# A change to a kernel

A Trainium2 kernel in raw Bass. Each change is traced through the code before it is run; then its result is given, and at the end why.

## The inputs

The reference program's inputs, by name, type and shape:

~~~text
L0_attn_a_x: float32 [8, 512, 128]
L0_attn_a_Wq: float32 [128, 128]
L0_attn_a_bq: float32 [128]
L0_attn_a_Wk: float32 [128, 128]
L0_attn_a_bk: float32 [128]
L0_attn_a_Wv: float32 [128, 128]
L0_attn_a_bv: float32 [128]
L0_attn_a_Wo: float32 [128, 128]
L0_attn_a_bo: float32 [128]
L0_attn_a_rel_emb: float32 [32, 16]
L0_attn_b_Wq: float32 [128, 128]
L0_attn_b_bq: float32 [128]
L0_attn_b_Wk: float32 [128, 128]
L0_attn_b_bk: float32 [128]
L0_attn_b_Wv: float32 [128, 128]
L0_attn_b_bv: float32 [128]
L0_attn_b_Wp: float32 [128, 128]
L0_attn_b_bp: float32 [128]
L0_ffn_gate_w: float32 [128, 8]
L0_ffn_gate_b: float32 [8]
L0_ffn_w1: float32 [8, 128, 512]
L0_ffn_b1: float32 [8, 512]
L0_ffn_w2: float32 [8, 512, 128]
L0_ffn_b2: float32 [8, 128]
L0_ffn_ws1: float32 [128, 512]
L0_ffn_bs1: float32 [512]
L0_ffn_ws2: float32 [512, 128]
L0_ffn_bs2: float32 [128]
~~~

## The kernel

This version passes the check below. Parts that the changes do not touch are left out, as marked.

~~~python
from contextlib import ExitStack
import concourse.bass as bass
from concourse import mybir
F32 = mybir.dt.float32
F32R = mybir.dt.float32r
BF16 = mybir.dt.bfloat16
F16 = mybir.dt.float16
ALU = mybir.AluOpType
ACT = mybir.ActivationFunctionType
AX = mybir.AxisListType
P = 128
NB, SEQ, D = 8, 512, 128
KB = SEQ // P
NBLK = NB * KB
H, HD = 16, 8
HH = H // 2
# ... lines 17 to 20 left out
NV = 3 * P
EPS = 1e-5
# ... lines 23 to 38 left out
SLOTB = ROUTED * KB
TILES = ROUTED + NB
MID = NB * SEQ // 2
PW = SEQ + (SEQ - P) + P + (SEQ - 2 * P)
# ... lines 43 to 50 stand in the diff
        if clear:
            ctx.callback(self.clear)
    def clear(self):
        self.nc.clear_and_free_semaphores(self.sems)
        self.nc.all_engine_barrier()
    def sb(self, name, shape, dt=F32):
        return self.ctx.enter_context(self.nc.sbuf_tensor(f"{self.prefix}_{name}", shape, dt))
    def bank(self, name, dt=F32):
        return self.ctx.enter_context(self.nc.psum_tensor(f"{self.prefix}_{name}_ps", [P, 2048 // (4 if dt == F32 else 2)], dt))
    def sem(self, name):
        if self.sems is None:
            return self.ctx.enter_context(self.nc.semaphore(f"{self.prefix}_{name}"))
        self.sems.append(self.nc.alloc_semaphore(f"{self.prefix}_{name}"))
        return self.sems[-1]
def load_constants(nc, ctx, x, resid, ident, identb, half_power, loaded):
    c = Core(nc, ctx, "init")
    zeroed, made = c.sem("zeroed"), c.sem("made")
    block = ctx.enter_context(nc.Block())
    rows = x.rearrange("b (k p) d -> p (b k) d", p=P)
    @block.sync
    def _(sp):
        for sem, blocks in zip(loaded, (slice(0, KB), slice(KB, NBLK))):
            sp.dma_start(resid[:, blocks, :], rows[:, blocks, :]).then_inc(sem, 16)
    @block.gpsimd
    def _(pool):
        nc.gpsimd.memset(half_power[:], -0.5)
        nc.gpsimd.memset(ident[:], 0.0).then_inc(zeroed, 1)
        nc.gpsimd.memset(identb[:], 0.0).then_inc(zeroed, 1)
# ... lines 79 to 82 left out
class RelativeTables:
    COPIES = 16
    def __init__(self, nc, c, given, psum, room, identb):
        self.nc, self.identb = nc, identb
        self.rel_emb, self.onehot, self.corner, self.scratch = given
# ... lines 88 to 97 left out
    def load(self, sp):
        sp.dma_start(self.rel, self.rel_emb).then_inc(self.s["rel_loaded"], 16)
        sp.dma_start(self.hot, self.onehot.rearrange("t b n -> b t n")).then_inc(self.s["rel_loaded"], 16)
    def store(self, sp):
        sp.wait_ge(self.s["vec_ready"], 1)
        dst = self.scratch.rearrange("t h c n -> h t c n")
        for t in range(4):
            sp.dma_start(dst[:, t], self.parts[:, t, :].unsqueeze(1).broadcast_to([H, self.COPIES, NV])).then_inc(
                self.s["stored"], 16)
        sp.wait_ge(self.s["stored"], 64)
    def spread(self, sp, t, tile, first, count, at, width, sem):
        for a in range(count // self.COPIES):
            src = bass.AP(self.scratch.tensor, t * H * self.COPIES * NV + P - 1 - self.COPIES * a,
                          [[NV - 1, self.COPIES], [self.COPIES * NV, H], [1, width]])
            into = slice(first + self.COPIES * a, first + self.COPIES * (a + 1))
            sp.dma_start(tile[into, :, at:at + width], src).then_inc(self.s[sem], 16)
# ... lines 114 to 118 left out
    def load_corners(self, sp, q, k):
        for which, tile in enumerate((q, k)):
            sp.dma_start(tile[CORNER:CORNER + CORNERS, :, :],
                         self.corner[which].unsqueeze(1).broadcast_to([CORNERS, H, SEQ])).then_inc(self.s["corner_loaded"], 16)
    def corners_loaded(self, pe, par):
        pe.wait_ge(self.s["corner_loaded"], 32 * (par + 1))
    def zero_far(self, pool):
# ... lines 126 to 131 left out
        for t in range(3):
            at = slice(TILE * t, TILE * (t + 1))
            pool.wait_ge(self.s["spare_zeroed"], 2 + t)
            nc.gpsimd.tensor_copy(self.stack[at, :], self.identb[at, at]).then_inc(self.s["spare_zeroed"], 1)
# ... lines 136 to 175 left out
class CausalTables:
    def __init__(self, nc, c, identb):
        self.nc, self.identb = nc, identb
# ... lines 179 to 188 left out
    def zero_far(self, pool):
# ... lines 190 to 193 left out
        nc.gpsimd.affine_select(out=self.keymask[:], in_=self.keymask[:], compare_op=ALU.is_ge, fill=MASK, base=0,
                                pattern=[[1, P]], channel_multiplier=-1).then_inc(self.made, 1)
        nc.gpsimd.affine_select(out=self.rowmask[:, 3 * P:], in_=self.rowmask[:, 3 * P:], compare_op=ALU.is_ge,
                                fill=MASK, base=0, pattern=[[-1, P]], channel_multiplier=1).then_inc(self.made, 1)
    def rows_ready(self, eng):
        eng.wait_ge(self.made, 2)
    keys_ready = rows_ready
    def add_bias(self, bank, col, h, width):
        return self.nc.tensor.matmul(bank[:, col:col + P], self.identb[:], self.keymask[:], start=False, stop=True,
# ... lines 203 to 209 stand in the diff
        scale = 1.0 if relative else SCALE
        qs = [c.sb(f"qs{i}", [P, H, SEQ], BF16) for i in range(2)]
        ks = [c.sb(f"ks{i}", [P, H, SEQ], BF16) for i in range(2)]
        wt = {n: c.sb(n, [P, D]) for n in ("wq", "wk", "wv", "wo")}
# ... lines 214 to 217 left out
        meanvar = c.sb("meanvar", [P, KB, 2])
        var_eps = c.sb("var_eps", [P, KB])
        rstd = c.sb("rstd", [P, KB])
        xn = c.sb("xn", [P, KB, D])
        xnT = [c.sb(f"xnT{i}", [P, SEQ]) for i in range(2)]
        xh, xl = c.sb("xh", [P, SEQ], F32R), c.sb("xl", [P, SEQ], F32R)
        wh, wl = ({n: c.sb(n + m, [P, D], F32R) for n in ("wq", "wk")} for m in "hl")
        qk32 = [c.sb(f"qk32_{i}", [P, SEQ]) for i in range(2)]
        rest = [c.sb(f"rest{i}", [P, SEQ]) for i in range(2)]
        qkp = [c.sb(f"qkp{i}", [P, 3, SEQ], BF16) for i in range(2)]
# ... lines 228 to 237 left out
        if whole is not None:
            pair = c.sb("pair", [P, 2, HID])
        if pending is not None:
            yrows, slotu, share = pending
            yg = c.sb("yg", [P, NB, 2, KB, D])
        row_ps = [c.bank(f"row{i}") for i in range(3)]
        col_ps = [c.bank(f"col{i}") for i in range(3)]
# ... lines 245 to 251 stand in the diff
        s = {n: c.sem(n) for n in names}
        block = ctx.enter_context(nc.Block())
        SLOTS = [(1, "turn_ctx", 3, "old"), (2, "turn_out", 0, "old"), (3, "project", 0, "old"), (4, "turn_x", 0, "new2"),
                 (5, "turn_max", 1, "cur"), (6, "q", 0, "new2"), (7, "k", 0, "new2"), (8, "turn_ctx", 0, "cur"),
                 (9, "turn_ctx", 1, "cur"), (10, "v", 0, "new"), (11, "turn_max", 0, "new"), (13, "turn_ctx", 2, "cur")]
        def valid(b, which):
            n = {"old": b - 1, "cur": b, "new": b + 1, "new2": b + 2}[which]
            return 0 <= n < NB
        EARLY = 4
        def slot_in(b, u):
            return u[0] - EARLY * ((b < 0 and u[3] == "new2") or (b == NB - 1 and u[1:3] == ("turn_max", 1)))
        uses = {b: sorted((slot_in(b, u),) + u[1:] for u in SLOTS if valid(b, u[3])) for b in range(-2, NB + 1)}
        first_use, total = {}, 0
# ... lines 265 to 278 stand in the diff
                if u[0] == slot:
                    yield u, base + n
        def earlier(like, base, what, arg):
            before = uses[like - 1]
            at = [n for n, u in enumerate(before) if u[1:3] == (what, arg)][0]
            return base - len(before) + at
        def number_of(like, base, what, arg):
            return base + [n for n, u in enumerate(uses[like]) if u[1:3] == (what, arg)][0]
        def batch_of(b, which):
            return b + {"old": -1, "cur": 0, "new": 1, "new2": 2}[which]
        @block.sync
        def _(sp):
            tables.load(sp)
            for n in ("wq", "wk", "wv", "wo"):
                sp.dma_start(wt[n][:], w[n]).then_inc(s["w_loaded"], 16)
            sp.dma_start(bias_q[:], w["bq"].unsqueeze(1)).then_inc(s["w_loaded"], 16)
            sp.dma_start(bias_k[:], w["bk"].unsqueeze(1)).then_inc(s["w_loaded"], 16)
            sp.dma_start(bias_v[:], w["bv"].partition_broadcast(P)).then_inc(s["w_loaded"], 16)
            sp.dma_start(bias_o[:], w["bo"].partition_broadcast(P)).then_inc(s["w_loaded"], 16)
            def load_half(m, par, half):
                heads = slice(HH * half, HH * (half + 1))
                for which, (dst, runs) in enumerate(((qs[par], QRUNS), (ks[par], KRUNS))):
                    sp.wait_ge(s[f"{'qk'[which]}_written"], (m + 1) * 48)
                    t = 0
                    for first, stride, count in runs:
# ... lines 304 to 307 left out
                        sp.dma_start(dst[HD * t:HD * (t + count), heads, :], of).then_inc(s[f"half{half}_loaded{par}"], 16)
                        t += count
            def clear_max(par, half):
                sp.dma_start(qs[par][MROW:MROW + 3, HH * half:HH * (half + 1), :], zeros).then_inc(s[f"half{half}_loaded{par}"], 16)
            def load_max(number, par, half, stored):
                sp.wait_ge(s["m_stored"], stored)
                sp.dma_start(qs[par][MROW:MROW + 3, HH * half:HH * (half + 1), :],
                             maxima[half].rearrange("(a h) q -> a h q", a=3)).then_inc(s["m_loaded"], 16)
            def store_halves(n):
                sp.wait_ge(s["raw_low"], n + 1)
                sp.dma_start(wsplit[bass.ds(n, 1)].squeeze(0), pair[:]).then_inc(s["halves_stored"], 16)
            def next_weights(n, like, j):
                if whole is None or not 0 <= like < NB - 2:
# ... lines 321 to 324 left out
                sp.dma_start(pair[:, 1], whole[bass.ds(n, 1)].squeeze(0)).then_inc(s["raw_loaded"], 16)
            def step(b, like, base):
                par = like % 2
                if 0 <= like < NB:
                    load_max(number_of(like, base, "turn_max", 1), par, 1, b * 32 + 32)
                next_weights(b * SPLITS, like, 0)
                if 0 <= like + 2 < NB:
                    m = b + 2
                    for part in range(3):
                        for which in range(2):
                            sp.wait_ge(s[f"part_{'qk'[which]}"], m * 3 + part + 1)
# ... lines 336 to 342 stand in the diff
                        sp.dma_start(zeros, qs[0][0:3, 0:HH, :]).then_inc(s["zeros_stored"], 16)
                        sp.wait_ge(s["zeros_stored"], 16)
                    if like >= 0:
                        sp.wait_ge(s["col_full"], b * (3 * H) + 3 * HH)
                    clear_max(par, 0)
                    load_half(m, par, 0)
                    if like == -2:
                        tables.store(sp)
                        tables.spread_rows(sp)
                if 0 <= like < NB - 1:
                    load_max(number_of(like, base, "turn_max", 0), 1 - par, 0, b * 32 + 48)
                next_weights(b * SPLITS + 1, like, 1)
                if 0 <= like + 2 < NB:
                    if like >= 0:
                        sp.wait_ge(s["col_full"], b * (3 * H) + 3 * H)
                    clear_max(par, 1)
                    load_half(m, par, 1)
                next_weights(b * SPLITS + 2, like, 2)
                if whole is not None and like == NB - 2:
                    store_halves(2 * NE - 1)
                if like == -2:
# ... lines 364 to 370 stand in the diff
        @block.gpsimd
        def _(pool):
            def step(b, like, base):
                if whole is not None and like == NB - 2:
                    split_weights(b * SPLITS - 1)
                if like == -2:
# ... lines 377 to 391 stand in the diff
                        gather_rows(like + 3, 0, 1)
# ... lines 393 to 404 stand in the diff
                        ins = nc.gpsimd.tensor_tensor(resid[:, bass.ds(m * KB + k, 1), :].squeeze(1),
                                                      resid[:, bass.ds(m * KB + k, 1), :].squeeze(1),
                                                      bias_o[:], ALU.add)
                    ins.then_inc(s["bias_added"], 1)
                    if like == -1:
                        gather_rows(2, 1, 2)
                    if like in (-1, 0):
                        for n in ((3, 4), (6, 7))[like + 1]:
                            gather_rows(n, 0, 2)
# ... lines 414 to 419 stand in the diff
                for r in range(first, last):
                    for k in range(KB):
                        at = r * NBLK + KB * n + k
                        nc.gpsimd.indirect_dma_start(
                            out=yg[:, n, r, k, :], out_offset=None, in_=yrows,
# ... lines 425 to 435 stand in the diff
            def rows(n, par, h):
                if isinstance(n, int) and n < 2 and h == 0:
                    tables.corners_loaded(pe, par)
                if h % HH == 0:
                    pe.wait_ge(s[f"half{h // HH}_loaded{par}"], (n - par) * (HALF_DMAS * 8) + HALF_DMAS * 16)
                for i, held in enumerate(ROWBANKS):
                    if not (isinstance(n, int) and n == 0 and h == 0):
                        pe.wait_ge(s["row_read"], n * (3 * H) + 3 * (h - 1) + i + 1)
                    for blk, col, width in held:
                        ins = nc.tensor.matmul(row_ps[i][:, col:col + width], qs[par][:, h, P * blk:P * (blk + 1)],
                                               ks[par][:, h, 0:width], start=True, stop=True)
                    ins.then_inc(s["row_full"], 1)
            def cols(b, par, h):
                if h % HH == 0:
                    pe.wait_ge(s["m_loaded"], b * 32 + (h // HH + 1) * 16)
                for i, held in enumerate(COLBANKS):
                    if not (isinstance(b, int) and b == 0 and h == 0):
# ... lines 453 to 473 left out
            def use(u, number, b, par):
                _, what, arg, which = u
                n = batch_of(b, which)
                npar = (par + {"old": 1, "cur": 0, "new": 1, "new2": 0}[which]) % 2
                if not (isinstance(number, int) and number == 0):
                    pe.wait_ge(s["work_read"], number)
                if what == "turn_x":
                    pe.wait_ge(s["xn_ready"], n + 1)
                    for k in range(KB):
                        ins = nc.tensor.transpose(work[:, P * k:P * (k + 1)], xn[:, k, :], ident[:])
                elif what in "qk":
                    if what == "q":
                        if isinstance(n, int) and n == 0:
                            pe.wait_ge(s["w_split"], 2)
                        pe.wait_ge(s["xl_ready"], n + 1)
# ... lines 489 to 513 left out
            def step(b, like, base):
                par = like % 2
                if like == -1:
                    tables.banks_free(pe)
                if like == 0:
                    tables.keys_ready(pe)
                for h in range(H):
                    if 0 <= like < NB:
                        cols(b, par, h)
                    if 0 <= like + 1 < NB:
                        rows(b + 1, 1 - par, h)
                    if h == 0 and 0 <= like - 1 < NB:
                        values(b - 1, 1 - par, 3)
                    if h in (4, 8, 12) and 0 <= like < NB:
                        values(b, par, h // 4 - 1)
                    for u, number in work_uses(like, base, h):
# ... lines 530 to 536 stand in the diff
            for n in ("wq", "wk"):
                nc.scalar.copy(wh[n][:], wt[n][:]).then_inc(s["w_high"], 1)
            act.wait_ge(s["bq_scaled"], 1)
            def probabilities(b, h):
                if h in PFREE and not (isinstance(b, int) and b * NGRP + PFREE[h] <= 0):
# ... lines 542 to 550 left out
            def read(u, number, b, par):
                _, what, arg, which = u
                n = batch_of(b, which)
                npar = (par + {"old": 1, "cur": 0, "new": 1, "new2": 0}[which]) % 2
                if what not in ("turn_x", "q", "k", "turn_max", "turn_out"):
                    return
                act.wait_ge(s["work_full"], number + 1)
# ... lines 558 to 564 left out
                elif what == "turn_max":
                    if not (isinstance(n, int) and n == 0 and arg == 0):
                        act.wait_ge(s["m_stored"], n * 32 + 16 * arg)
                    nc.scalar.copy(mT[:], work[0:3 * HH, :].bitcast(BF16)[:, 0:SEQ]).then_inc(s["work_read"], 1)
                    act.wait_ge(s["work_read"], number + 1)
                    act.dma_start(maxima[arg], mT[:]).then_inc(s["m_stored"], 16)
# ... lines 571 to 573 left out
                ins.then_inc(s["work_read"], 1)
            def round_part(b, like, base, h):
                for which, first in ((0, 6), (1, 7)):
                    part = h - first + EARLY * (like < 0)
# ... lines 578 to 580 left out
                    if part == 0:
                        act.wait_ge(s["work_read"], number_of(like, base, "qk"[which], 0) + 1)
                        if not (isinstance(m, int) and m == 0):
                            act.wait_ge(s[f"{'qk'[which]}_written"], m * 48)
                    else:
                        act.wait_ge(s[f"rest_{'qk'[which]}"], m * 2 + part)
                    src = (qk32[which], rest[which], qk32[which])[part]
                    nc.scalar.copy(qkp[which][:, part], src[:]).then_inc(s[f"part_{'qk'[which]}"], 1)
            def step(b, like, base):
                par = like % 2
                for h in range(H):
                    if 0 <= like < NB:
                        probabilities(b, h)
                    if h == 0 and 0 <= like - 1 < NB:
                        outputs(b - 1, 3)
                    if h in (4, 8, 12) and 0 <= like < NB:
                        outputs(b, h // 4 - 1)
                    for u, number in work_uses(like, base, h):
# ... lines 599 to 605 stand in the diff
                for k in range(KB):
# ... lines 607 to 615 stand in the diff
            def norm(m):
                dve.wait_ge(s["ln_rstd"], m + 1)
                dve.wait_ge(s["ln_mv"], m + 1)
                for k in range(KB):
                    ins = nc.vector.tensor_scalar(xn[:, k, :], resid[:, bass.ds(m * KB + k, 1), :].squeeze(1),
                                                  meanvar[:, k, 0:1], rstd[:, k:k + 1], ALU.subtract, ALU.mult)
                ins.then_inc(s["xn_ready"], 1)
            def mix(n):
# ... lines 624 to 626 left out
                for r in range(2):
                    for k in range(KB):
                        at = KB * n + k
                        ins = nc.vector.scalar_tensor_tensor(resid[:, at, :], yg[:, n, r, k, :], share[:, r, at:at + 1],
                                                             resid[:, at, :], ALU.mult, ALU.add)
                    ins.then_inc(s["mixed"], 1)
                    dve.wait_ge(s["mixed"], 2 * n + r + 1)
# ... lines 634 to 640 stand in the diff
                                                             MASK, ALU.add, ALU.max, rowmax[:, h, blk:blk + 1])
                    ins.then_inc(s["row_read"], 1)
            def split_max(n, half, turned):
                src = rowmax[:, HH * half:HH * (half + 1), :].rearrange("p h k -> p k h")
                dve.wait_ge(s["row_read"], n * (3 * H) + 3 * HH * (half + 1))
                at = n * 8 + 4 * half
                if turned is not None:
                    dve.wait_ge(s["work_read"], turned + 1)
                nc.vector.tensor_scalar(mparts[:, :, 0, :], src, -1.0, None, ALU.mult).then_inc(s["m_chain"], 1)
                dve.wait_ge(s["m_chain"], at + 1)
                nc.vector.scalar_tensor_tensor(max_rest[:, 0], src, -1.0, mparts[:, :, 0, :], ALU.mult,
                                               ALU.subtract).then_inc(s["m_chain"], 1)
# ... lines 653 to 655 left out
                nc.vector.tensor_tensor(max_rest[:, 1], max_rest[:, 0], mparts[:, :, 1, :], ALU.subtract).then_inc(s["m_chain"], 1)
                dve.wait_ge(s["m_chain"], at + 4)
                nc.vector.tensor_copy(mparts[:, :, 2, :], max_rest[:, 1]).then_inc(s["m_split"], 1)
            def read(u, number, b, par):
                _, what, arg, which = u
                n = batch_of(b, which)
                npar = (par + {"old": 1, "cur": 0, "new": 1, "new2": 0}[which]) % 2
                if what == "turn_ctx":
                    dve.wait_ge(s["work_full"], number + 1)
                    turned = work[:].rearrange("p (x c) -> p x c", c=32)
                    count = n * NGRP + arg
                    nc.vector.reciprocal(rsum[:], turned[:, :, HD]).then_inc(s["r_ready"], 1)
                    dve.wait_ge(s["r_ready"], count + 1)
                    inv = rsum[:].rearrange("p (k t) -> p k t", t=4)
                    ins = nc.vector.tensor_tensor(ctxn[:, :, 4 * arg:4 * arg + 4, :],
# ... lines 671 to 679 stand in the diff
                    ins = nc.vector.tensor_tensor(vaug[npar][:, :, :, 0:HD],
                                                  work[:].rearrange("p (k h d) -> p k h d", h=H, d=HD), bias, ALU.add)
                    ins.then_inc(s["work_read"], 1)
                elif what == "project":
                    dve.wait_ge(s["work_full"], number + 1)
                    dve.wait_ge(s["bias_added"], n + 1)
# ... lines 686 to 696 stand in the diff
                for v in vaug:
                    nc.vector.memset(v[:, :, :, HD:32], 0.0).then_inc(s["v_set"], 1)
                dve.wait_ge(s["v_set"], 2)
                for v in vaug:
                    nc.vector.memset(v[:, :, :, HD:HD + 1], 1.0).then_inc(s["v_set"], 1)
                nc.vector.memset(ks[1][:].bitcast(F32), TWO_ONES).then_inc(s["k_set"], 1)
            def step(b, like, base):
                par = like % 2
                if like < 0:
                    if loaded:
                        dve.wait_ge(loaded[like + 2], 16)
                    mix(like + 2)
                    norm_stats(b + 2)
                    norm(b + 2)
                if like == -2:
                    dve.wait_ge(s["w_high"], 2)
                    for n in ("wq", "wk"):
                        nc.vector.tensor_tensor(wl[n][:], wt[n][:], wh[n][:].bitcast(F32), ALU.subtract).then_inc(s["w_split"], 1)
                if like == NB - 1:
                    split_max(b, 1, earlier(like, base, "turn_max", 0))
                for h in range(H):
                    if like == -1 and h == 0:
                        tables.rows_ready(dve)
                    if 0 <= like + 1 < NB:
                        maxima(b + 1, h)
                    for u, number in work_uses(like, base, h):
                        read(u, number, b, par)
                    if h == 3 and 0 <= like < NB - 1:
                        split_max(b, 1, earlier(like, base, "turn_max", 0))
                    if h == 9 and 0 <= like + 1 < NB:
                        split_max(b + 1, 0, number_of(like, base, "turn_max", 1) if like >= 0 else None)
                    if like == 0 and h in MIX_AT:
                        mix(MIX_AT[h])
                    if like == NB - 3 and h == 0:
# ... lines 731 to 745 stand in the diff
        gate_w, gate_b = c.sb("gate_w", [P, E]), c.sb("gate_b", [P, E])
        stats = c.sb("stats", [P, 2, KB, 6])
        meanvar = c.sb("meanvar", [P, 2, KB, 2])
        var_eps = c.sb("var_eps", [P, 2, KB])
        rstd = c.sb("rstd", [P, 2, KB])
        xn = [c.sb(f"xn{i}", [P, KB, D]) for i in range(2)]
        xnT = c.sb("xnT", [P, NBLK * P])
# ... lines 753 to 763 left out
        before, ones = c.sb("before", [P, P], BF16), c.sb("ones", [P, P], BF16)
# ... lines 765 to 778 left out
        xh, xl = ([c.sb(f"{n}{i}", [P, SEQ], F32R) for i in range(2)] for n in ("xh", "xl"))
# ... lines 780 to 824 left out
        def _(sp):
# ... lines 826 to 831 left out
            for b in range(NB):
                sp.wait_ge(s["xn_ready"], b + 1)
                sp.dma_start(into[:, b], xn[b % 2][:]).then_inc(s[f"xn_stored{b % 2}"], 16)
# ... lines 835 to 839 left out
            def load_w1(j):
                e = expert_of(j)
                sp.dma_start(w1[j % 2][:].bitcast(F32), wsplit[bass.ds(e * 2, 1)].squeeze(0)).then_inc(s[f"w1_{j % 2}_full"], 16)
            def load_w2(j):
                e = expert_of(j)
                sp.dma_start(w2[j % 2][:].bitcast(F32).rearrange("p t k d -> p t (k d)"),
                             wsplit[bass.ds(e * 2 + 1, 1)].squeeze(0)).then_inc(s[f"w2_{j % 2}_full"], 16)
            def load_bias(j):
                e = expert_of(j)
                sp.dma_start(bias[j % 3][:], w["bias"][bass.ds(e, 1)].squeeze(0)).then_inc(s[f"bias{j % 3}_full"], 16)
# ... lines 850 to 874 left out
            if out is not None:
                rows = out.rearrange("b (k p) d -> p (b k) d", p=P)
                for b in range(NB):
                    sp.wait_ge(s["shared_added"], b + 1)
                    sp.wait_ge(s["mixed"], 2 * b + 2)
                    sp.dma_start(rows[:, blocks(b), :], resid[:, blocks(b), :]).then_inc(s["out_stored"], 16)
                sp.wait_ge(s["out_stored"], 16 * NB)
        @block.gpsimd
        def _(pool):
            def rstds(b):
                pool.wait_ge(s["ln_mv"], b + 1)
                nc.gpsimd.tensor_scalar(var_eps[:, b % 2], meanvar[:, b % 2, :, 1], EPS, None, ALU.add).then_inc(s["ln_eps"], 1)
                pool.wait_ge(s["ln_eps"], b + 1)
                nc.gpsimd.tensor_tensor(rstd[:, b % 2], var_eps[:, b % 2], half_power[:], ALU.pow).then_inc(s["ln_rstd"], 1)
            def rank(b):
# ... lines 890 to 901 left out
                nc.gpsimd.tensor_tensor(margin[:, blocks(b), :], less[:, :, :, 0], less[:, :, :, 1], ALU.add).then_inc(s["ranked"], 1)
# ... lines 903 to 924 left out
            def gather_x(i):
# ... lines 926 to 931 left out
                for k in range(KB):
                    n = KB * i + k
                    nc.gpsimd.indirect_dma_start(
                        out=xg[i % 3][:, k, :], out_offset=None, in_=xrows,
                        in_offset=bass.IndirectOffsetOnAxis(ap=index[:, n:n + 1], axis=0)).then_inc(s[f"xg{i % 3}_full"], 16)
            def gather_y(b):
# ... lines 938 to 944 left out
                for r in range(2):
                    for k in range(KB):
                        n = r * NBLK + KB * b + k
                        nc.gpsimd.indirect_dma_start(
                            out=yg[b % 3][:, r, k, :], out_offset=None, in_=yrows,
                            in_offset=bass.IndirectOffsetOnAxis(ap=slotu[:, n:n + 1], axis=0)).then_inc(s[f"yg{b % 3}_full"], 16)
            def low_of_shared(b):
                pool.wait_ge(s["xh_ready"], b + 1)
                nc.gpsimd.tensor_tensor(xl[b % 2][:], xnT[:, tokens(b)], xh[b % 2][:].bitcast(F32),
                                        ALU.subtract).then_inc(s["xl_ready"], 1)
            def ids(q):
                at, first = slice(CHUNK * q, CHUNK * (q + 1)), CHUNK * q % NBLK
                pool.wait_ge(s["high_ready"], q + 1)
                nc.gpsimd.tensor_tensor(highid[:, at], highhot[:, at],
                                        token[:, first:first + CHUNK].unsqueeze(2).broadcast_to([P, CHUNK, SLOTB]),
                                        ALU.mult).then_inc(s["id_made"], 1)
# ... lines 961 to 983 left out
        def _(pe):
            def turn_x(b):
                pe.wait_ge(s["xn_ready"], b + 1)
# ... lines 987 to 1000 left out
            def ranks():
# ... lines 1002 to 1006 left out
                for n in range(NBLK):
                    rest = NBLK - n
# ... lines 1009 to 1023 left out
            def turn_gathered(j):
                pe.wait_ge(s[f"xg{j % 3}_full"], 16 * KB * uses_of(j, 3))
                pe.wait_ge(s["xnT_ready"], NB)
                if j > 0:
                    pe.wait_ge(s["xl_ready"], routed_at + j)
# ... lines 1029 to 1036 left out
            def weights_loaded(i, which):
                if is_shared(i):
                    pe.wait_ge(s["shared_loaded"], 48)
                else:
                    j = i - routed_at
                    pe.wait_ge(s[f"{which}_{j % 2}_full"], 16 * uses_of(j, 2))
            def hidden(i):
                weights_loaded(i, "w1")
                into = weights(i)[0]
                pe.wait_ge(s["xl_ready"], i + 1)
# ... lines 1047 to 1116 left out
        def _(act):
            def bring(b):
                act.wait_ge(s["turned"], b + 1)
                nc.scalar.copy(xnT[:, tokens(b)], front_turn[b % FRONT_BANKS][:]).then_inc(s["xnT_ready"], 1)
# ... lines 1121 to 1127 left out
            def high_part(i):
                if i >= 2:
                    act.wait_ge(s["hid_full"], HC * (i - 1))
                if is_shared(i):
                    act.wait_ge(s["xnT_ready"], i - shared_at + 1)
                    nc.scalar.copy(xh[i % 2][:], xnT[:, tokens(i - shared_at)]).then_inc(s["xh_ready"], 1)
                else:
                    act.wait_ge(s["xg_turned"], i - routed_at + 1)
                    nc.scalar.copy(xh[i % 2][:], turn_ps[:]).then_inc(s["xh_ready"], 1)
# ... lines 1137 to 1207 left out
        def _(dve):
# ... lines 1209 to 1213 left out
            def norm_stats(b):
                for k in range(KB):
                    ins = nc.vector.bn_stats(stats[:, b % 2, k, :], resid[:, KB * b + k, :])
                ins.then_inc(s["ln_stats"], 1)
                dve.wait_ge(s["ln_stats"], b + 1)
                for k in range(KB):
                    ins = nc.vector.bn_aggr(meanvar[:, b % 2, k, :], stats[:, b % 2, k, :])
                ins.then_inc(s["ln_mv"], 1)
            def norm(b):
                dve.wait_ge(s["ln_rstd"], b + 1)
                dve.wait_ge(s["ln_mv"], b + 1)
                if b >= 2:
                    dve.wait_ge(s["turned"], b - 1)
                    dve.wait_ge(s[f"xn_stored{b % 2}"], 16 * (b // 2))
                for k in range(KB):
                    ins = nc.vector.tensor_scalar(xn[b % 2][:, k, :], resid[:, KB * b + k, :], meanvar[:, b % 2, k, 0:1],
                                                  rstd[:, b % 2, k:k + 1], ALU.subtract, ALU.mult)
                ins.then_inc(s["xn_ready"], 1)
            def logits(b):
                dve.wait_ge(s["logit_full"], b + 1)
                nc.vector.tensor_tensor(logit[:, blocks(b), :], logit_ps.rearrange("p (k e) -> p k e", e=E),
                                        gate_b[:].unsqueeze(1).broadcast_to([P, KB, E]), ALU.add).then_inc(s["logit_read"], 1)
# ... lines 1236 to 1240 left out
            def choose(half):
# ... lines 1242 to 1247 left out
                nc.vector.tensor_tensor(chosen[:, at, :], top2[:, 0, at], top2[:, 1, at], ALU.add).then_inc(s["chosen_ready"], 1)
            def top_gap(half):
# ... lines 1250 to 1253 left out
                nc.vector.tensor_tensor(gap[:, at], top[:, 1, at], top[:, 0, at], ALU.subtract).then_inc(s["gap_ready"], 1)
# ... lines 1255 to 1290 left out
            def low_part(i):
                dve.wait_ge(s["xh_ready"], i + 1)
                whole = xnT[:, tokens(i - shared_at)] if is_shared(i) else turn_ps[:]
                if i >= 2:
                    dve.wait_ge(s["hid_full"], HC * (i - 1))
                nc.vector.tensor_tensor(xl[i % 2][:], whole, xh[i % 2][:].bitcast(F32), ALU.subtract).then_inc(s["xl_ready"], 1)
            def split(i, k):
# ... lines 1298 to 1305 left out
                nc.vector.tensor_tensor(hl[i % 2][:, k, :], hid[k][:], hh[i % 2][:, k, :].bitcast(F32),
                                        ALU.subtract).then_inc(s["h_split"], 1)
            def bring_back(i):
                dve.wait_ge(s["back_full"], i + 1)
                if is_shared(i):
                    b = i - shared_at
                    rows = resid[:, blocks(b), :].rearrange("p k d -> p (k d)")
                    dve.wait_ge(s["xn_ready"], b + 1)
                    nc.vector.tensor_tensor(rows, back_ps[:], rows, ALU.add).then_inc(s["shared_added"], 1)
# ... lines 1315 to 1329 left out
            def index_made():
                nc.vector.tensor_copy(slotu[:], slot[:]).then_inc(s["slots_ready"], 1)
                dve.wait_ge(s["order_full"], 1)
                nc.vector.tensor_scalar(index[:], order_ps, float(MID), None, ALU.add).then_inc(s["index_ready"], 1)
# ... lines 1334 to 1390 left out
def hybrid(nc, x, a, m, f, rel_emb, onehot, corner, out):
    nc.disable_value_cache = True
    with ExitStack() as ctx:
        resid = ctx.enter_context(nc.sbuf_tensor("resid", [P, NBLK, D], F32))
        ident = ctx.enter_context(nc.sbuf_tensor("ident", [P, P], F32))
        identb = ctx.enter_context(nc.sbuf_tensor("identb", [P, P], BF16))
        half_power = ctx.enter_context(nc.sbuf_tensor("half_power", [P, KB], F32))
        zeros = nc.dram_tensor("zeros", (3, HH, SEQ), BF16, kind="Internal").ap()
        share = ctx.enter_context(nc.sbuf_tensor("share", [P, 2, NBLK], F32))
        slotu = ctx.enter_context(nc.sbuf_tensor("slotu", [P, 2 * NBLK], mybir.dt.uint32))
        xrows = nc.dram_tensor("x_rows", (NB * SEQ, D), F32, kind="Internal").ap()
        yrows = nc.dram_tensor("y_rows", (ROUTED * SEQ, D), F32, kind="Internal").ap()
        wsplit = nc.dram_tensor("w_halves", (2 * NE, P, 2, HID), F32, kind="Internal").ap()
        scratch = nc.dram_tensor("qk_parts", (2, 2, 3, HD, H, SEQ), BF16, kind="Internal").ap()
# ... lines 1405 to 1417 stand in the diff
    import math
    import numpy as np
    n = np.maximum(np.stack([np.arange(NV) - (P - 1), 2 * P - 1 - np.arange(NV)]), 0)
# ... lines 1421 to 1425 left out
def corner_rows():
    import numpy as np
    rows = np.zeros((2, KB, P // TILE - 1, KB, P // TILE, TILE), np.float32)
# ... lines 1429 to 1434 left out
def kernel(**inputs):
# ... lines 1436 to 1440 left out
    def given(name, a):
        a = np.ascontiguousarray(a)
        arrays[f"in_{name}"] = a
        return nc.dram_tensor(f"in_{name}", a.shape, mybir.dt.from_np(a.dtype), kind="ExternalInput").ap()
# ... lines 1445 to 1462 left out
    rel_emb = given("rel_emb", of("attn_a", "rel_emb"))
    onehot = given("onehot", distance_onehot())
    corner = given("corner", corner_rows()).bitcast(BF16)
# ... lines 1466 to 1469 left out
~~~

## The check

Each version is built for the chip and then run in the instruction-level simulator with its race detector on. The run must end, and the outputs must be finite and agree with the reference within bounds. A version can fail by a data race, a semaphore race, a deadlock, NaN or inf, wrong values, a read of memory that it has not written, or a refusal by the build. The simulator fills memory that was never written with NaN and refuses most reads of bytes that still belong to an earlier tile.

## Change 1, to the kernel above

~~~diff
--- before.py
+++ after.py
@@ -43,8 +43,6 @@
 PCOL = {0: (0, 0), 1: (SEQ, P), 3: (2 * SEQ - P, 3 * P), 2: (2 * SEQ, 2 * P)}
 ROWBANKS = [[(3, 0, 512)], [(2, 0, 384), (0, 384, 128)], [(1, 0, 256)]]
 COLBANKS = [[(0, 0, 512)], [(1, 0, 384), (3, 384, 128)], [(2, 0, 256)]]
-def settle(eng, passed):
-    eng.sem_inc(passed, 1)
 class Core:
     def __init__(self, nc, ctx, prefix, clear=False):
         self.nc, self.ctx, self.prefix, self.sems = nc, ctx, prefix, [] if clear else None
@@ -203,7 +201,7 @@
                                      skip_group_check=True)
     def row_bias(self, h, width):
         return self.rowmask[:, SEQ - width:]
-def attention(nc, name, resid, ident, identb, half_power, passed, w, relative, scratch, maxima, zeros, loaded, whole=None,
+def attention(nc, name, resid, ident, identb, half_power, w, relative, scratch, maxima, zeros, loaded, whole=None,
               wsplit=None, pending=None):
     with ExitStack() as ctx:
         c = Core(nc, ctx, name, clear=relative is not None)
@@ -245,7 +243,7 @@
         out_ps = c.bank("out")
         work = c.bank("work")
         tables = RelativeTables(nc, c, relative, row_ps[0:2], prob, identb) if relative else CausalTables(nc, c, identb)
-        names = ("w_loaded zeros_stored q_set k_set v_set bq_scaled ln_stats ln_mv ln_eps ln_rstd xn_ready part_q part_k rest_q rest_k "
+        names = ("w_loaded zeros_stored q0_set q1_set k_set v_set bq_scaled ln_stats ln_mv ln_eps ln_rstd xn_ready part_q part_k rest_q rest_k "
                  "q_written k_written half0_loaded0 half1_loaded0 half0_loaded1 half1_loaded1 row_full row_read m_chain m_split m_stored m_loaded col_full exp_done "
                  " pv_done out_read work_full work_read r_ready bias_added w_high w_split xl_ready raw_loaded raw_high raw_low halves_stored mixed").split()
         names += [f"yg{b}_full" for b in range(NB)] if pending is not None else []
@@ -265,14 +263,8 @@
         for b in range(-2, NB + 1):
             first_use[b] = total
             total += len(uses[b])
-        LOOP0, LOOPS = 1, 2
-        def run(eng, step):
-            for b in range(-2, LOOP0):
-                step(b, b, first_use[b])
-            with eng.Fori(0, LOOPS) as i:
-                for r in range(2):
-                    step(i * 2 + LOOP0 + r, LOOP0 + r, i * (2 * len(SLOTS)) + first_use[LOOP0 + r])
-            for b in range(LOOP0 + 2 * LOOPS, NB + 1):
+        def run(step):
+            for b in range(-2, NB + 1):
                 step(b, b, first_use[b])
         def work_uses(kind_b, base, slot):
             for n, u in enumerate(uses[kind_b]):
@@ -336,7 +328,7 @@
                             sp.dma_start(scratch[par, which, part].rearrange("d h n -> h d n"),
                                          qkp[which][:, part]).then_inc(s[f"{'qk'[which]}_written"], 16)
                     if like < 0:
-                        sp.wait_ge(s["q_set"], like + 3)
+                        sp.wait_ge(s[f"q{par}_set"], 1)
                         sp.wait_ge(s["k_set"], like + 3)
                         tables.load_corners(sp, qs[par], ks[par])
                     if like == -2:
@@ -364,7 +356,7 @@
                     tables.spread_keys(sp)
                 if like == -1:
                     load_max(number_of(like, base, "turn_max", 0), 1 - par, 0, 16)
-            run(sp, step)
+            run(step)
             sp.wait_ge(s["w_loaded"], 128)
             if whole is not None:
                 sp.wait_ge(s["halves_stored"], 16 * 2 * NE)
@@ -377,15 +369,12 @@
                     gather_rows(0, 0, 2)
                 if 0 <= like + 2 < NB:
                     m = b + 2
-                    pool.wait_ge(s["ln_mv"], m + 1)
-                    settle(pool, passed["pool"])
-                    nc.gpsimd.tensor_scalar(var_eps[:], meanvar[:, :, 1], EPS, None, ALU.add).then_inc(s["ln_eps"], 1)
-                    pool.wait_ge(s["ln_eps"], m + 1)
-                    nc.gpsimd.tensor_tensor(rstd[:], var_eps[:], half_power[:], ALU.pow).then_inc(s["ln_rstd"], 1)
+                    normalise(m)
                     if like == -2:
                         pool.wait_ge(s["w_loaded"], 128)
                         nc.gpsimd.tensor_scalar(bias_qs[:], bias_q[:], scale, None, ALU.mult).then_inc(s["bq_scaled"], 1)
-                        nc.gpsimd.memset(qs[0][:].bitcast(F32), 0.0).then_inc(s["q_set"], 1)
+                    if like >= 0:
+                        low_of_x(m, number_of(like, base, "turn_x", 0))
                     if whole is not None and 1 <= like:
                         split_weights(b * SPLITS - 1)
                     if like <= -1:
@@ -393,12 +382,14 @@
                     if like == 0:
                         gather_rows(5, 0, 2)
                     for part in range(2):
-                        pool.wait_ge(s["part_q"], m * 3 + part + 1)
-                        src, dst = ((qk32, rest), (rest, qk32))[part]
-                        nc.gpsimd.tensor_tensor(dst[0][:], src[0][:], qkp[0][:, part], ALU.subtract).then_inc(s["rest_q"], 1)
+                        for which in range(1 if like < 0 else 2):
+                            pool.wait_ge(s[f"part_{'qk'[which]}"], m * 3 + part + 1)
+                            src, dst = ((qk32, rest), (rest, qk32))[part]
+                            nc.gpsimd.tensor_tensor(dst[which][:], src[which][:], qkp[which][:, part],
+                                                    ALU.subtract).then_inc(s[f"rest_{'qk'[which]}"], 1)
                     if like == -2:
                         gather_rows(1, 1, 2)
-                        nc.gpsimd.memset(qs[1][:].bitcast(F32), 0.0).then_inc(s["q_set"], 1)
+                        nc.gpsimd.memset(qs[1][:].bitcast(F32), 0.0).then_inc(s["q1_set"], 1)
                         tables.zero_far(pool)
                     pool.wait_ge(s["xn_ready"], m + 1)
                     for k in range(KB):
@@ -414,6 +405,21 @@
                     if whole is not None and like >= 0:
                         split_weights(b * SPLITS)
                         split_weights(b * SPLITS + 1)
+            def normalise(m):
+                pool.wait_ge(s["ln_mv"], m + 1)
+                nc.gpsimd.tensor_scalar(var_eps[:], meanvar[:, :, 1], EPS, None, ALU.add).then_inc(s["ln_eps"], 1)
+                pool.wait_ge(s["ln_eps"], m + 1)
+                nc.gpsimd.tensor_tensor(rstd[:], var_eps[:], half_power[:], ALU.pow).then_inc(s["ln_rstd"], 1)
+                if m < 2:
+                    return
+                pool.wait_ge(s["ln_rstd"], m + 1)
+                for k in range(KB):
+                    ins = nc.gpsimd.tensor_scalar(xn[:, k, :], resid[:, bass.ds(m * KB + k, 1), :].squeeze(1),
+                                                  meanvar[:, k, 0:1], rstd[:, k:k + 1], ALU.subtract, ALU.mult)
+                ins.then_inc(s["xn_ready"], 1)
+            def low_of_x(m, number):
+                pool.wait_ge(s["work_read"], number + 1)
+                nc.gpsimd.tensor_tensor(xl[:], xnT[m % 2][:], xh[:].bitcast(F32), ALU.subtract).then_inc(s["xl_ready"], 1)
             def gather_rows(n, first, last):
                 if pending is None:
                     return
@@ -425,11 +431,10 @@
                             in_offset=bass.IndirectOffsetOnAxis(ap=slotu[:, at:at + 1], axis=0)).then_inc(s[f"yg{n}_full"], 16)
             def split_weights(n):
                 pool.wait_ge(s["raw_loaded"], n * 16 + 16)
-                settle(pool, passed["pool"])
                 nc.gpsimd.tensor_copy(pair[:, 0].bitcast(F32R), pair[:, 1]).then_inc(s["raw_high"], 1)
                 pool.wait_ge(s["raw_high"], n + 1)
                 nc.gpsimd.tensor_tensor(pair[:, 1].bitcast(F32R), pair[:, 1], pair[:, 0], ALU.subtract).then_inc(s["raw_low"], 1)
-            run(pool, step)
+            run(step)
         @block.tensor
         def _(pe):
             pe.wait_ge(s["w_loaded"], 128)
@@ -530,7 +535,7 @@
                         use(u, number, b, par)
                     if like == -2 and h == 2:
                         tables.look_up(pe)
-            run(pe, step)
+            run(step)
         @block.scalar
         def _(act):
             act.wait_ge(s["w_loaded"], 128)
@@ -599,7 +604,7 @@
                         read(u, number, b, par)
                     if 0 <= like + 2 < NB:
                         round_part(b, like, base, h)
-            run(act, step)
+            run(step)
         @block.vector
         def _(dve):
             def norm_stats(m):
@@ -607,9 +612,8 @@
                     ins = nc.vector.bn_stats(stats[:, k, :], resid[:, bass.ds(m * KB + k, 1), :].squeeze(1))
                 ins.then_inc(s["ln_stats"], 1)
                 dve.wait_ge(s["ln_stats"], m + 1)
-                if not (isinstance(m, int) and m == 0):
-                    dve.wait_ge(s["ln_rstd"], m)
-                settle(dve, passed["dve"])
+                if m > 0:
+                    dve.wait_ge(s["xn_ready"], m)
                 for k in range(KB):
                     ins = nc.vector.bn_aggr(meanvar[:, k, :], stats[:, k, :])
                 ins.then_inc(s["ln_mv"], 1)
@@ -634,7 +638,6 @@
             def maxima(n, h):
                 for i, held in enumerate(ROWBANKS):
                     dve.wait_ge(s["row_full"], n * (3 * H) + 3 * h + i + 1)
-                    settle(dve, passed["dve"])
                     for blk, col, width in held:
                         bias = tables.row_bias(h, width)
                         ins = nc.vector.tensor_tensor_reduce(row_ps[i][:, col:col + width], row_ps[i][:, col:col + width], bias, 1.0,
@@ -671,9 +674,6 @@
                                                   turned.rearrange("p (k t) c -> p k t c", t=4)[:, :, :, 0:HD],
                                                   inv.unsqueeze(3).broadcast_to([P, KB, 4, HD]), ALU.mult)
                     ins.then_inc(s["work_read"], 1)
-                elif what == "turn_x":
-                    dve.wait_ge(s["work_read"], number + 1)
-                    nc.vector.tensor_tensor(xl[:], xnT[npar][:], xh[:].bitcast(F32), ALU.subtract).then_inc(s["xl_ready"], 1)
                 elif what == "v":
                     dve.wait_ge(s["work_full"], number + 1)
                     bias = bias_v[:].rearrange("p (h d) -> p h d", d=HD).unsqueeze(1).broadcast_to([P, KB, H, HD])
@@ -686,11 +686,6 @@
                     rows = resid[:, bass.ds(n * KB, KB), :]
                     ins = nc.vector.tensor_tensor(rows, work[:].rearrange("p (k d) -> p k d", d=D), rows, ALU.add)
                     ins.then_inc(s["work_read"], 1)
-            def rest_of_k(m, part):
-                if 0 <= part < 2:
-                    dve.wait_ge(s["part_k"], m * 3 + part + 1)
-                    src, dst = ((qk32, rest), (rest, qk32))[part]
-                    nc.vector.tensor_tensor(dst[1][:], src[1][:], qkp[1][:, part], ALU.subtract).then_inc(s["rest_k"], 1)
             MIX_AT = {0: 2, 4: 3, 6: 4, 9: 5, 13: 6}
             def prepare():
                 tables.make_vectors(dve)
@@ -731,15 +726,12 @@
                         mix(NB - 1)
                     if h == 1 and 0 <= like and like + 2 < NB:
                         norm_stats(b + 2)
-                    if h == 2 and 0 <= like and like + 2 < NB:
-                        norm(b + 2)
-                    if 0 <= like + 2 < NB:
-                        rest_of_k(b + 2, h - 7 + EARLY * (like < 0))
                     if like == -2 and h == 0:
                         nc.vector.memset(ks[0][:].bitcast(F32), TWO_ONES).then_inc(s["k_set"], 1)
+                        nc.vector.memset(qs[0][:].bitcast(F32), 0.0).then_inc(s["q0_set"], 1)
                 if like == -2:
                     prepare()
-            run(dve, step)
+            run(step)
 def ffn(nc, name, resid, ident, half_power, w, xrows, yrows, wsplit, share, slotu, early, out=None):
     with ExitStack() as ctx:
         c = Core(nc, ctx, name, clear=out is None)
@@ -1405,13 +1397,12 @@
         maxima = nc.dram_tensor("maxima", (2, 3 * HH, SEQ), BF16, kind="Internal").ap()
         vectors = nc.dram_tensor("bias_vectors", (4, H, 16, NV), BF16, kind="Internal").ap()
         loaded = [ctx.enter_context(nc.semaphore(n)) for n in ("first_loaded", "rest_loaded")]
-        passed = {n: ctx.enter_context(nc.semaphore(n + "_passed")) for n in ("dve", "pool")}
         with ExitStack() as first:
             load_constants(nc, first, x, resid, ident, identb, half_power, loaded)
-        attention(nc, "a", resid, ident, identb, half_power, passed, a, (rel_emb, onehot, corner, vectors), scratch, maxima, zeros, loaded,
+        attention(nc, "a", resid, ident, identb, half_power, a, (rel_emb, onehot, corner, vectors), scratch, maxima, zeros, loaded,
                   f["whole"], wsplit)
         ffn(nc, "f", resid, ident, half_power, f, xrows, yrows, wsplit, share, slotu, True)
-        attention(nc, "m", resid, ident, identb, half_power, passed, m, None, scratch, maxima, zeros, None,
+        attention(nc, "m", resid, ident, identb, half_power, m, None, scratch, maxima, zeros, None,
                   pending=(yrows, slotu, share))
         ffn(nc, "g", resid, ident, half_power, f, xrows, yrows, wsplit, share, slotu, False, out)
 def distance_onehot():
~~~

### Trace

1. The hunks, in order.
 - `settle` is deleted, with its calls and the `passed` argument.
 - `q_set` splits into `q0_set` and `q1_set`.
 - `run` loses its `Fori`; the steps for b from -2 to NB become plain Python.
 - Sync waits on `q{par}_set` >= 1.
 - Pool: `normalise(m)` takes over var_eps and rstd, and writes `xn` for m >= 2. `low_of_x` writes `xl` when like >= 0. The residual loop covers `which` in `range(1 if like < 0 else 2)`. The `qs[0]` memset leaves Pool.
 - Vector: `bn_aggr` waits on `xn_ready` instead of `ln_rstd`. The `turn_x` branch, `rest_of_k`, its call and the h == 2 `norm` call are removed. A memset of `qs[0]` is added.
 - `hybrid` drops the `passed` semaphores.

2. Loop removal. The old run did b = -2..0 directly, then i = 0, 1 with r = 0, 1 giving b = 1..4, then b = 5..8. The new range(-2, 9) gives the same steps, each with base `first_use[b]`. The old base was i * 24 + first_use[1 + r]; b = 1..4 each have all 12 slots valid (b + 2 <= 6, b - 1 >= 0), so the values agree. `isinstance(n, int)` tests now see ints everywhere, but they fire only for 0 or small values, which came from unrolled steps before. `isinstance(n, int) and n < 2` behaves the same, because rows(n = 1) ran at b = 0, outside the loop. Nothing is lost here.

3. `settle` removal. It only did `eng.sem_inc(passed, 1)`, and no printed line waits on `passed`. Neighbouring waits such as `pool.wait_ge(s["raw_loaded"], n * 16 + 16)` and `dve.wait_ge(s["row_full"], ...)` remain. No wait left with it.

4. `q0_set` / `q1_set`. At like = -2, par = 0, sync waits on `q0_set` >= 1, which the vector memset after h = 0 of step -2 supplies. At like = -1, par = 1, it waits on `q1_set` >= 1, from Pool's memset at like = -2. Each semaphore has one increment. Could the vector memset be blocked? Before it stand the `loaded` wait, mix(0), norm_stats(0), norm(0), the `w_high` wait of 2 and the h = 0 reads; ACT issues the two `w_high` copies at its start, after `w_loaded`. It is reachable.

5. Normalisation, m = 0 and 1. Vector calls `norm_stats` and `norm` in its `like < 0` block, and Pool's `normalise` returns at `if m < 2` after rstd. `xn_ready` reaches 1 then 2. For m = 1, `bn_aggr` waits on `xn_ready` >= 1, so meanvar is not rewritten under norm(0). Pool rewrites rstd for m = 1 only after `ln_mv` >= 2, which follows that wait. For m = 2 and later Pool writes `xn` after `ln_rstd` >= m + 1, which orders rstd across the Q7 cores; vector's next `bn_aggr` waits for `xn_ready` >= m. This closes. An `xn` rewrite against PE's transposes of m - 1: reaching `ln_mv` m + 1 places vector past waits of earlier steps, the same place from which `norm` was called before.

6. `xl` producers. PE, for `q`, executes `pe.wait_ge(s["xl_ready"], n + 1)`. At b = -2 the uses are turn_x (slot 4 - 4 = 0), q (2) and k (3), each with n = 0. So PE needs `xl_ready` >= 1 at number 1. Who supplies it? Formerly vector's `elif what == "turn_x"` branch did, after `work_read` >= 1, for every n. That branch is deleted without a guard. The replacement is `if like >= 0: low_of_x(m, ...)`, whose first call is like = 0, m = 2. Neither like = -2 nor like = -1 calls it.

7. Is there another producer of attention's `xl_ready`? The remaining vector `read` goes from `turn_ctx` to `v` to `project`; `prepare` and `step` print no subtraction into `xl`. Parts of ACT's `read` are left out, but they are unchanged. The old per-n counts n + 1 matched vector's single increment per batch, so an additional unchanged producer would have made the passing code's count run ahead. ffn's `xl_ready` belongs to its own `Core`. Hence for m = 0 the count stays at 0 as far as printed lines show.

8. Could Pool reach like = 0 anyway and supply the count late? In step -2 Pool executes `pool.wait_ge(s["part_q"], m * 3 + part + 1)` = 1. ACT increments `part_q` in `round_part` after `act.wait_ge(s["work_read"], number_of(like, base, "qk"[which], 0) + 1)` = 2, and that read needs q's matmuls on PE. PE stands at `xl_ready` >= 1. The cycle is PE -> Pool's step 0 -> Pool's step -2 -> ACT -> PE. There is no exit.

9. The `rest_k` side. ACT's `round_part` for k, parts 1 and 2, waits on `act.wait_ge(s["rest_k"], m * 2 + part)` = 1 and 2 for m = 0. `rest_of_k` is gone from vector, and Pool's loop for like = -2 is `range(1)`, so `which` is 0 alone and only `rest_q` rises. For like = -1 it is the same. Even if q had passed, ACT would stop at `rest_k` >= 1, since Pool first handles `which` = 1 at like = 0, m = 2. So two independent counts are short by two for the first batches.

10. Remaining places. The Pool operands are SBUF (`xnT`, `xh`, `qk32`, `rest`, `qkp`, `resid`), which suits the Trainium skill's PSUM page rule that GpSimd cannot touch PSUM. No buffer is added, so space does not grow. In the steady state, `low_of_x` waits on `work_read` number + 1 for turn_x, as the old vector branch did.

11. Weighing. The missing `xl_ready` for m = 0 is met in the first step of the first attention, on every schedule: PE waits at q, and ACT, Pool and then sync queue up behind it. The build has no evident reason to refuse. Before that point the accesses traced are ordered, so no race is found to come first. The forecast is a hang.

Verdict before the run: it deadlocks (chance of passing: 4 in 100).

### Result

The version deadlocked.

~~~text
DeadlockException: Deadlock detected!
simulate(): machine quiescent with 57 timeline(s) still parked — deadlock:
  core 0 I-488: parked on SemWait { wait: SyncWait { sync_type: semaphore, id: 126, ant_name: Some("a_part_q"), wait_mode: sem_ge_imm, wait_value: Some(1), wait_reg: None }, receive_overhead_ns: 35 }
  core 0 I-5728: parked on SemWait { wait: SyncWait { sync_type: semaphore, id: 146, ant_name: Some("a_work_full"), wait_mode: sem_ge_imm, wait_value: Some(2), wait_reg: None }, receive_overhead_ns: 8 }
[cut]
~~~

## Trying a fix

Steps 6 to 9 found this fault. I-488 waits for `a_part_q` >= 1, Pool's wait for m = 0; I-5728 waits for `a_work_full` >= 2, q's fill, which PE withholds at `xl_ready` >= 1. The list is cut. Vector must again supply `xl` and `rest_k` for batches 0 and 1.

~~~diff
--- before.py
+++ after.py
@@ -675,4 +675,7 @@
                                                   inv.unsqueeze(3).broadcast_to([P, KB, 4, HD]), ALU.mult)
                     ins.then_inc(s["work_read"], 1)
+                elif what == "turn_x" and n < 2:
+                    dve.wait_ge(s["work_read"], number + 1)
+                    nc.vector.tensor_tensor(xl[:], xnT[npar][:], xh[:].bitcast(F32), ALU.subtract).then_inc(s["xl_ready"], 1)
                 elif what == "v":
                     dve.wait_ge(s["work_full"], number + 1)
@@ -687,4 +690,9 @@
                     ins = nc.vector.tensor_tensor(rows, work[:].rearrange("p (k d) -> p k d", d=D), rows, ALU.add)
                     ins.then_inc(s["work_read"], 1)
+            def rest_of_k(m, part):
+                if 0 <= part < 2:
+                    dve.wait_ge(s["part_k"], m * 3 + part + 1)
+                    src, dst = ((qk32, rest), (rest, qk32))[part]
+                    nc.vector.tensor_tensor(dst[1][:], src[1][:], qkp[1][:, part], ALU.subtract).then_inc(s["rest_k"], 1)
             MIX_AT = {0: 2, 4: 3, 6: 4, 9: 5, 13: 6}
             def prepare():
@@ -727,4 +735,6 @@
                     if h == 1 and 0 <= like and like + 2 < NB:
                         norm_stats(b + 2)
+                    if like < 0:
+                        rest_of_k(b + 2, h - 7 + EARLY)
                     if like == -2 and h == 0:
                         nc.vector.memset(ks[0][:].bitcast(F32), TWO_ONES).then_inc(s["k_set"], 1)
~~~

Vector makes one `xl` and two `rest_k` increments for each of m = 0 and 1, and Pool starts at m = 2, so the counts continue without a gap or a double. The handover looks ordered: Pool's first increments follow ACT's turn_x read and `part_k` of batch 2, after the earlier waits. The main risk is a hidden race or cycle in the work newly placed on Pool, which the hang had covered. Chance of passing: 84 in 100.

The patched version passed the check.

The run confirms that the two restored Vector producers together remove the hang and that no hidden race or cycle shows; the patched version was not run on a chip. "Pool's wait for m = 0" is not settled: sync also waits for `part_q` >= 1 in step -2. The patch cures the fault. It gives up only moving `xl` and `rest_k` off Vector for batches 0 and 1. No run tested the `rest_k` hunks alone.

## Why change 1 failed

The deciding rule, from the code, is that a wait with no reachable increment never ends; a producer placed behind that wait in the cycle does not count. Before the change, Vector's unguarded `turn_x` branch and `rest_of_k` supplied every batch, the first two included. The Trainium skill's debugging page lists unsatisfiable semaphore waits as a cause of hangs, so a chip would hang too; not run there.

The trace in hindsight. Steps 6 to 8 decided it: no `xl_ready` for m = 0, and Pool unable to get past `part_q` >= 1.

Step 5, "the same place from which `norm` was called before", is false: `norm` ran at h == 2, while Pool may now start after `norm_stats` at h == 1. PE's in-order matmuls and Vector's earlier `row_full` waits still put the transposes of m - 1 before it. In the same step, "vector's next `bn_aggr` waits for `xn_ready` >= m" is one short if m is the batch that Pool has just normalised: the next call, for m + 1, waits for m + 1, so the order still closes.

Step 9, "short by two for the first batches", is false for `rest_k` over both batches: two parts for each of two batches make four; `xl_ready` lacks two.

Step 7 rested partly on left-out ACT lines; the result agrees with its reading. The second fault of step 9 is absent from the patched version, but no run stopped there.

To carry over. When work moves to another engine under a guard such as `like >= 0`, count the increments for the prologue batches as well, and check that the new producer can be reached before the waits that depend on it.
